# A change to a kernel

A Trainium2 kernel in raw Bass. Each change is traced through the code before it is run; then its result is given, and at the end why.

## The inputs

From the reference program:

~~~python
kernel_name = 'mk_conv_attn_hybrid_d2_conv_nchw256_r4_ddac19'
~~~

The reference program's inputs, by name, type and shape:

~~~text
x: float32 [4, 64, 56, 56]
L0_conv_w1c: float32 [32, 64]
L0_conv_b1c: float32 [32]
L0_conv_w2c: float32 [32, 64]
L0_conv_b2c: float32 [32]
L0_conv_w3c: float32 [64, 64]
L0_conv_b3c: float32 [64]
L0_conv_bn1_g: float32 [32]
L0_conv_bn1_b: float32 [32]
L0_conv_bn1_m: float32 [32]
L0_conv_bn1_v: float32 [32]
L0_conv_cw1: float32 [32, 32]
L0_conv_bn2_g: float32 [32]
L0_conv_bn2_b: float32 [32]
L0_conv_bn2_m: float32 [32]
L0_conv_bn2_v: float32 [32]
L0_conv_cw2: float32 [8, 32]
L0_conv_cw2_b: float32 [8]
L1_attn_att_w: float32 [192]
L1_attn_z_w: float32 [64, 128]
L1_attn_z_b: float32 [64]
L1_attn_r_w: float32 [64, 128]
L1_attn_r_b: float32 [64]
L1_attn_f_w: float32 [64, 128]
L1_attn_f_b: float32 [64]
L1_ffn_Wg: float32 [64, 8]
L1_ffn_bg: float32 [8]
L1_ffn_W1: float32 [8, 64, 256]
L1_ffn_b1: float32 [8, 256]
L1_ffn_W2: float32 [8, 256, 64]
L1_ffn_b2: float32 [8, 64]
~~~

## The kernel

This version passes the check below. Parts that the changes do not touch are left out, as marked.

~~~python
from contextlib import ExitStack
import numpy as np
import concourse.bass as bass
from concourse import mybir
F32 = mybir.dt.float32
F16 = mybir.dt.float16
ALU = mybir.AluOpType
ACT = mybir.ActivationFunctionType
AX = mybir.AxisListType
B, C, H, W = 4, 64, 56, 56
PIX = H * W
PAIRS = B // 2
K, PAD = 7, 3
# ... lines 14 to 16 left out
NQ = 4
ROWS = 8
CH = ROWS * W
NCH = H // ROWS
STEPS = 2 * K
# ... lines 22 to 25 left out
BANK = 512
EPS = 1e-5
def taps(j):
    return j // 2, NQ * (j % 2), NQ if j % 2 == 0 else K - NQ
def columns(parts):
    at, out = 0, {}
# ... lines 32 to 35 left out
CONV_COLS, CONV_N = columns([
    ("w1", PAIRS * 128), ("w2", PAIRS * 128), ("w3", 2 * PAIRS * 128), ("cw1", 128), ("cw2", 32),
    ("pair_mean", 128), ("tap_sum", 32), ("tap_sum_all", 128), ("ident", 128),
# ... lines 39 to 41 left out
def conv_prepare(nc, x, consts, tok_c, cst, tok, x1, x2p, x3st, x3_dram, x3_sent):
    with ExitStack() as ctx:
        def sb(name, shape, dt=F32):
            return ctx.enter_context(nc.sbuf_tensor(name, shape, dt))
        def sem(name):
            return ctx.enter_context(nc.semaphore(name))
        xin = sb("cp_xin", [128, PAIRS, PIX])
        xn = sb("cp_xn", [128, PAIRS, PIX])
# ... lines 50 to 64 left out
        moments = sem("cp_moments")
        grouped = sem("cp_grouped")
        var_ready = sem("cp_var_ready")
# ... lines 68 to 74 stand in the diff
        evac_done = sem("cp_evac_done")
        padded = sem("cp_padded")
        CUTS = (slice(0, 4 * CH), slice(4 * CH, PIX))
# ... lines 78 to 80 left out
        def mat(name, i=0, n=128):
            a = CONV_COLS[name][0] + i * n
            return cst[:, a:a + n]
        with nc.Block() as block:
            @block.sync
            def _(sp):
# ... lines 87 to 92 left out
                for b in range(B):
                    dst = bass.AP(tensor=x3_dram.tensor, offset=b * NH * SP * STAGE,
# ... lines 95 to 98 left out
            def _(pool):
# ... lines 100 to 104 left out
            def _(v):
# ... lines 106 to 124 left out
                v.tensor_scalar(cwt[:, :], mat("cw1"), tmp[:, 1:2], None, ALU.mult).then_inc(bn_ready, 1)
                v.wait_ge(cw_turned, 1)
                v.tensor_copy(mat("cw1"), psx[:, 1, 0, 0:128]).then_inc(cw_copied, 1)
# ... lines 128 to 161 left out
            def _(act):
# ... lines 163 to 165 left out
                for k in range(NCH):
                    act.wait_ge(conv_done, k + 1)
                    ps = psx[:, k % 2, :, 0:CH]
                    rows = slice(PAD + k * ROWS, PAD + (k + 1) * ROWS)
# ... lines 170 to 179 left out
            def _(pe):
                pe.wait_ge(c_in, 16)
                pe.wait_ge(bn_ready, 1)
                pe.transpose(psx[:, 1, 0, 0:128], cwt[:, :], mat("ident")).then_inc(cw_turned, 1)
                pe.wait_ge(moments, 1)
                pe.matmul(psx[:, 0, 0, 0:4], mat("pair_mean"), mom[:, :, :].rearrange("p t m -> p (t m)"),
                          start=True, stop=True).then_inc(grouped, 1)
                for k in range(NCH):
# ... lines 188 to 191 left out
                    for o, name, i in ((0, "w1", 0), (1, "w2", 0), (2, "w3", 0), (3, "w3", PAIRS)):
                        for t in range(PAIRS):
                            if k == 0 and o == 0:
                                pe.wait_ge(xn_ready, t + 1)
                            part = slice(64 * t, 64 * t + 64)
                            ins = pe.matmul(psx[part, k % 2, o, 0:CH], mat(name, i + t)[:, part],
                                            xn[:, t, k * CH:(k + 1) * CH], start=True, stop=True,
                                            tile_position=(0, 64 * t))
                    ins.then_inc(conv_done, 1)
def conv_main(nc, x, cst, front, win, x3_dram, x3_sent, conv_out, tres_in, last_in):
    with ExitStack() as ctx:
        def sb(name, shape, dt=F32):
            return ctx.enter_context(nc.sbuf_tensor(name, shape, dt))
        def psum(name, shape):
            return ctx.enter_context(nc.psum_tensor(name, shape, F32))
        def sem(name):
            return ctx.enter_context(nc.semaphore(name))
        diff = sb("cm_diff", [128, 2, NQ, CH])
        hid = sb("cm_hid", [128, 2, 2, 2, CH])
        lg = sb("cm_lg", [128, 2, STEPS, CH])
        prod = sb("cm_prod", [128, 2, NQ, CH])
        top = sb("cm_top", [128, CH])
# ... lines 214 to 219 stand in the diff
        ps_lg = psum("cm_ps_lg", [128, BANK])
        ps_acc = psum("cm_ps_acc", [128, 2, BANK])
        ps_den = psum("cm_ps_den", [128, BANK])
# ... lines 223 to 227 left out
        logit_out = sem("cm_logit_out")
# ... lines 229 to 233 left out
        prod_done = sem("cm_prod_done")
        acc_done = sem("cm_acc_done")
        acc_out = sem("cm_acc_out")
# ... lines 237 to 242 stand in the diff
        lanes_done = sem("cm_lanes_done")
        gathered = sem("cm_gathered")
# ... lines 245 to 250 stand in the diff
            return cst[:, a:a + n]
        def vec(name):
            a = CONV_COLS["vec"][0] + VEC[name]
# ... lines 254 to 264 left out
        def stage(i, par, known, j, d):
            back, k = divmod(j - d, STEPS)
            if known is not None and not 0 <= known + back < NCH:
                return None
            return i + back, (par + back) % 2, k
        with nc.Block() as block:
            @block.sync
            def _(sp):
                sp.sem_inc(out_free, 1)
                sp.wait_ge(x3_sent, 64)
                def body(i, par, known):
                    if known is None or known < NCH:
                        if known is None or known >= 2:
                            sp.wait_ge(prod_done, (i - 1) * HALVES)
                        for q in range(NQ):
                            src = bass.AP(tensor=x3_dram.tensor, offset=q + i * (ROWS * WP),
                                          ap=[[SP * STAGE, B * NH], [STAGE, SP], [1, WIN]])
                            sp.dma_start(win[32 * q:32 * q + 32, par, :, :], src).then_inc(win_in[par], 16)
                    if known is None or known >= 2:
                        c = i - 2
                        sp.wait_ge(out_done, c + 1)
                        for r in range(4):
                            dst = bass.AP(tensor=conv_out.tensor, offset=r * PIX + c * CH,
                                          ap=[[C * PIX, B], [SP * PIX, NH], [4 * PIX, 2], [1, CH]])
# ... lines 289 to 291 left out
                    if known == NCH:
                        sp.wait_ge(sub_done, NCH * STEPS)
                        sp.wait_ge(prod_done, (NCH - 1) * HALVES)
                        for t in range(PAIRS):
                            fetch(t, slice(0, PIX - CH), tres_in[t])
# ... lines 297 to 300 left out
                        .then_inc(arrived, 16)
                schedule(sp, body)
                for t in range(PAIRS):
# ... lines 304 to 309 stand in the diff
            def _(v):
                def sub(i, par, j, early):
                    dy, x0, n = taps(j)
                    if not early:
                        v.wait_ge(hid_done, i * HALVES + 2 * (j - 1))
                    a = bass.AP(tensor=front, offset=i * CH, ap=[[PIX + PADDED, 128], [0, n], [1, CH]])
                    b = bass.AP(tensor=front, offset=i * (ROWS * WP) + PIX + dy * WP + x0,
                                ap=[[PIX + PADDED, 128], [1, n], [WP, ROWS], [1, W]])
                    v.tensor_tensor(diff[:, j % 2, 0:n, :].rearrange("p n (r c) -> p n r c", c=W),
                                    a.rearrange("p n (r c) -> p n r c", c=W), b, ALU.subtract).then_inc(sub_done, 1)
                def running(c, par, k):
                    n = 32 * taps(k)[2]
                    v.wait_ge(logit_out, c * STEPS + k + 1)
                    if k == 0:
                        v.tensor_copy(top[:, :], lg[:, par, k, :]).then_inc(run_done, 1)
                    else:
                        v.wait_ge(run_done, c * STEPS + k)
# ... lines 327 to 333 left out
                def shift(c, par, k):
                    n = 32 * taps(k)[2]
                    if k == 0:
                        v.wait_ge(topb_done, c + 1)
# ... lines 338 to 346 stand in the diff
                    for hs in range(2):
                        if not (known_c == 0 and k == 0):
                            v.wait_ge(acc_done, c * HALVES + 2 * k + hs - 1)
                        wv = win[:, par, 4 * hs:4 * hs + 4, dy * WP:(dy + ROWS) * WP] \
                            .rearrange("p s (r c) -> p s r c", c=WP)[:, :, :, x0:x0 + W]
                        ev = lg[:, par, k, :].unsqueeze(1).broadcast_to([128, 4, CH])
                        v.tensor_tensor(prod[:, hs, :, :].rearrange("p s (r c) -> p s r c", c=W), wv,
                                        ev.rearrange("p s (r c) -> p s r c", c=W), ALU.mult).then_inc(prod_done, 1)
# ... lines 355 to 363 stand in the diff
                    for j in range(STEPS):
                        at = stage(i, par, known, j, -1)
                        if at:
                            sub(*at, early=(known == 0 and at[2] < 2 and j < 2))
                        at = stage(i, par, known, j, STEPS + SHIFT_D)
                        if at:
                            shift(*at)
                        at = stage(i, par, known, j, 2)
                        if at:
                            running(*at)
                        back = stage(i, par, known, j, STEPS + SUM_D)
                        if back:
# ... lines 376 to 383 stand in the diff
            def _(act):
                def front(i, par, j):
                    n = taps(j)[2]
                    act.wait_ge(sub_done, i * STEPS + j + 1)
                    act.activation(diff[:, j % 2, 0:n, :], diff[:, j % 2, 0:n, :], ACT.Relu).then_inc(relu_done, 1)
                def hidden(i, par, j, known):
                    n = taps(j)[2]
                    for a in range(2):
                        m = min(2, n - 2 * a)
                        act.wait_ge(hid_done, i * HALVES + 2 * j + a + 1)
                        if not (known == 0 and j < 2):
                            act.wait_ge(logit_done, i * STEPS + j - 1)
                        act.activation(hid[:, j % 2, a, 0:m, :], ps_hid[:, a, 0:m, 0:CH], ACT.Relu,
                                       bias=vec("t2")).then_inc(hrelu_done, 1)
                def exponent(c, par, k):
                    n = 32 * taps(k)[2]
                    act.wait_ge(shift_done, c * STEPS + k + 1)
                    act.activation(lg[0:n, par, k, :], lg[0:n, par, k, :], ACT.Exp).then_inc(exp_done, 1)
                def logits(c, par, k, known_c):
                    n = 32 * taps(k)[2]
                    act.wait_ge(logit_done, c * STEPS + k + 1)
                    if known_c is None or known_c >= 2:
                        act.wait_ge(acc_done, (c - 2) * HALVES + 2 * k + 2)
                    act.activation(lg[0:n, par, k, :], ps_lg[0:n, 0:CH], ACT.Identity,
                                   bias=vec("cw2b")[0:n]).then_inc(logit_out, 1)
                def gather(c):
                    act.wait_ge(run_done, (c + 1) * STEPS)
                    for q in range(1, NQ):
                        ins = act.copy(tq[:, q - 1, :], top[32 * q:32 * q + 32, :])
                    ins.then_inc(gathered, 1)
                def scatter(c):
                    if not (isinstance(c, int) and c == 0):
                        act.wait_ge(shift_done, c * STEPS)
                    act.wait_ge(top_done, (c + 1) * TOPS)
                    for q in range(NQ):
                        ins = act.copy(topb[32 * q:32 * q + 32, :], tq[:, 0, :])
                    ins.then_inc(topb_done, 1)
                def body(i, par, known):
                    for j in range(STEPS):
                        at = stage(i, par, known, j, -1)
                        if at:
                            front(*at)
                        at = stage(i, par, known, j, 0)
                        if at:
                            hidden(*at, known)
# ... lines 429 to 437 stand in the diff
                        at = stage(i, par, known, j, 1)
                        if at:
                            logits(*at, known_c=at[0] if known is not None else None)
                        at = stage(i, par, known, j, 2)
                        if at and j == 1:
                            gather(at[0])
                        if j == SUM_D - 1 and (known is None or known >= 2):
                            act.wait_ge(acc_done, (i - 1) * HALVES)
                            act.wait_ge(out_free, i - 1)
                            act.copy(dsum[:, :], ps_den[:, 0:CH])
                            act.copy(cout[:, :, :], ps_acc[:, :, 0:CH]).then_inc(acc_out, 1)
# ... lines 449 to 451 left out
            def _(pe):
                def hidden(i, par, j, known):
                    n = taps(j)[2]
                    pe.wait_ge(relu_done, i * STEPS + j + 1)
                    for a in range(2):
                        m = min(2, n - 2 * a)
                        if not (known == 0 and j == 0):
                            pe.wait_ge(hrelu_done, i * HALVES + 2 * j + a - 1)
                        for b in range(m):
# ... lines 461 to 474 stand in the diff
                            pe.wait_ge(hrelu_done, c * HALVES + 2 * k + q // 2 + 1)
                        ins = pe.matmul(ps_lg[32 * q:32 * q + 32, 0:CH], mat("cw2", 32), hid[:, k % 2, q // 2, q % 2, :],
                                        start=True, stop=True, tile_position=(0, 32 * q))
# ... lines 478 to 484 stand in the diff
                    pe.wait_ge(exp_done, c * STEPS + k + 1)
                    pe.matmul(ps_den[32 * r:32 * r + 32, 0:CH], mat("tap_sum", 32), lg[:, par, k, :],
                              start=(k < NQ), stop=(k >= STEPS - NQ), tile_position=(0, 32 * r))
                    for hs in range(2):
                        pe.wait_ge(prod_done, c * HALVES + 2 * k + hs + 1)
                        for r in range(4):
                            ins = pe.matmul(ps_acc[32 * r:32 * r + 32, hs, 0:CH], mat("tap_sum", 32),
                                            prod[:, hs, r, :], start=(k == 0), stop=(k == STEPS - 1),
                                            tile_position=(0, 32 * r))
                        ins.then_inc(acc_done, 1)
                def body(i, par, known):
                    for j in range(STEPS):
# ... lines 497 to 510 stand in the diff
                schedule(pe, body)
TT = 128
NT = -(-PIX // TT)
LAST = PIX - (NT - 1) * TT
GROUP = 4
NG = -(-NT // GROUP)
E, HID = 8, 256
HT = E * HID // 128
# ... lines 519 to 525 stand in the diff
    ("w1", E * HID), ("w2", HT * C), ("b1", HT), ("b2", EP), ("wg", 2 * E), ("bg", 2 * E), ("rank", 2 * E),
    ("spread", 2 * EP * 128)])
TVEC = {n: i for i, n in enumerate(["keep", "one", "wa", "wb", "wc", "bz", "br", "bf"])}
def tokens_of_front(front):
    return front[:, 0:PAIRS * PIX].rearrange("p (t n) -> p t n", t=PAIRS)
def second_window(win):
# ... lines 532 to 539 stand in the diff
    return range(GROUP * g, min(NT, GROUP * (g + 1)))
def attention(nc, tok, tres, xa, xhat, xT, xs, vh, vl, wa, attn, tres_in, last_in, t1_dram, in_t):
    with ExitStack() as ctx:
        def sb(name, shape, dt=F32):
            return ctx.enter_context(nc.sbuf_tensor(name, shape, dt))
        def psum(name, shape):
            return ctx.enter_context(nc.psum_tensor(name, shape, F32))
        def sem(name):
            return ctx.enter_context(nc.semaphore(name))
        QT = CH // NORM
        RO = QT * NCH
        PER_SLOT = 3
        DEN_AT, TURN_AT, PROJECT_AT = 5, 10, 11
# ... lines 553 to 555 left out
        mpart = sb("at_mpart", [NORM, QT, NCH])
        mtop = sb("at_mtop", [NORM, QT])
        mrow = sb("at_mrow", [QT, NORM], F16)
        proj = sb("at_proj", [128, 2, 128])
        vbias = sb("at_vbias", [128, 1])
        rden = sb("at_rden", [128, CH])
# ... lines 562 to 567 left out
        hi = [attn[:, B - PAIRS + t, :].bitcast(F16)[:, 0:PIX] for t in range(PAIRS)]
        lo = [attn[:, B - PAIRS + t, :].bitcast(F16)[:, PIX:2 * PIX] for t in range(PAIRS)]
# ... lines 570 to 606 left out
        den_done = sem("at_den_done")
        attn_out = sem("at_attn_out")
        def mat(name, i=0, n=128):
            a = TOK_COLS[name][0] + i * n
            return tok[:, a:a + n]
# ... lines 612 to 628 left out
        def before(b, q, n):
            return (b - 1, NCH + q - n) if isinstance(q, int) and q < n else (b, q - n)
        def first_bank(k):
            return ps_s[:, k % 4 // 2, k % 2, 0:CH]
        with nc.Block() as block:
            @block.sync
            def _(sp):
# ... lines 636 to 638 left out
                def stack(t):
                    sp.wait_ge(stored[t], 16)
                    sp.wait_ge(split, t + 1)
                    for i in range(2):
                        part = slice(64 * i, 64 * i + 64)
                        sp.dma_start(xs[0:64, 2 * t + i, :], hi[t][part, :]).then_inc(spread[t], 16)
                        sp.dma_start(xs[64:128, 2 * t + i, :], lo[t][part, :]).then_inc(spread[t], 16)
                def maxima(b, q):
                    sp.wait_ge(top_half, q + (b * NCH + 1))
                    sp.dma_start(vh[127:128, b, columns_of(q)].rearrange("p (a t) -> p a t", t=NORM),
# ... lines 649 to 661 left out
            def _(pool):
# ... lines 663 to 668 left out
            def _(pe):
                def turn(t, g):
                    if t * NG + g >= 2:
                        pe.wait_ge(turned_out, t * NG + g - 1)
                    for n in group_tiles(g):
                        w = tile_tokens(n)
                        ins = pe.transpose(ps_m[0:w, (t * NG + g) % 2, (n % GROUP) * 128:(n % GROUP) * 128 + 128],
                                           tres[:, t, n * TT:n * TT + w], mat("ident"))
                    ins.then_inc(turned, 1)
                def turn_back(t, g):
                    if t * NG + g >= 2:
                        pe.wait_ge(back_out, t * NG + g - 1)
                    for n in group_tiles(g):
                        w = tile_tokens(n)
                        ins = pe.transpose(ps_a[:, (t * NG + g) % 2, (n % GROUP) * TT:(n % GROUP) * TT + w],
                                           xT[0:w, t, n, :], mat("ident")[0:w, 0:w])
# ... lines 685 to 722 left out
                pe.matmul(ps_s[:, 0, 1, 0:1], mat("drop"), vec("wb"), start=True, stop=True).then_inc(folded, 1)
# ... lines 724 to 740 left out
                def denominators(m, k, n, par):
                    pe.wait_ge(sums_out, n + 1)
                    pe.matmul(ps_a[:, par, 0:CH], mat("den"), attn[:, m, columns_of(k)], start=True,
                              stop=True).then_inc(den_done, 1)
                def body(b, q, i, par):
# ... lines 746 to 754 left out
                    for s in range(SL):
# ... lines 756 to 770 left out
                        if s == DEN_AT and step not in ((0, 0), (0, 1)):
                            denominators(*before(b, q, 2), i - 2, par)
                        if s == TURN_AT and b < B:
                            pe.wait_ge(top_done, i + 1)
                            pe.transpose(ps_m[0:QT, 1 - par, 0:NORM], mtop[:, :],
                                         mat("ident")[0:NORM, 0:NORM]).then_inc(top_turned, 1)
# ... lines 777 to 783 left out
                denominators(B - 1, NCH - 1, B * NCH - 1, 1 - B % 2)
            @block.scalar
            def _(act):
# ... lines 787 to 790 left out
                def body(b, q, i, par):
                    step = (b, q) if isinstance(q, int) else None
# ... lines 793 to 796 left out
                    for s in range(SL):
                        if step != (0, 0):
# ... lines 799 to 802 left out
                            elif NP <= s < SL - 1:
                                act.wait_ge(sum_done, n * SL + s - NP + 1)
                            elif s < NP and step != (0, 1):
# ... lines 806 to 812 left out
                def turn_out(t, g):
# ... lines 814 to 816 left out
                    act.copy(xT[0:w, t, tiles[0]:tiles[-1] + 1, :].rearrange("p n c -> p (n c)"),
# ... lines 818 to 821 left out
                def turn_back_out(t, g):
# ... lines 823 to 825 left out
                    act.copy(xhat[:, t, tiles[0] * TT:tiles[0] * TT + n],
# ... lines 827 to 847 left out
            def _(v):
# ... lines 849 to 860 left out
                def add(t):
                    v.wait_ge(tres_in[t], 32)
                    early, late = slice(0, PIX - CH), slice(PIX - CH, PIX)
# ... lines 864 to 895 left out
                for i in range(2):
                    part = slice(64 * i, 64 * i + 64)
                    for d in range(2):
                        ins = v.tensor_scalar(proj[part, i, 64 * d:64 * d + 64], mat("drop")[part, 0:64],
                                              vec("wc")[part], None, ALU.mult)
                link(ins)
                for i in range(2):
                    part = slice(64 * i, 64 * i + 64)
                    v.tensor_copy(proj[part, i, 63:64], vec("wa")[part])
# ... lines 905 to 920 left out
                ones(0)
                ones(1).then_inc(ready, 1)
# ... lines 923 to 929 stand in the diff
                    v.reciprocal(rden[:, :], ps_a[:, par, 0:CH]).then_inc(attn_out, 1)
                def multiply(m, k, n):
                    v.wait_ge(attn_out, n + 2)
                    v.tensor_tensor(attn[:, m, columns_of(k)], attn[:, m, columns_of(k)], rden[:, :],
                                    ALU.mult).then_inc(divided, 1)
                def body(b, q, i, par):
                    step = (b, q) if isinstance(q, int) else None
                    for e in range(RO):
                        if b < B:
                            v.wait_ge(rough_done, i * RO + e + 1)
                            v.tensor_reduce(mpart[:, e // NCH, e % NCH:e % NCH + 1], ps_m[0:NORM, (e + par) % 2, 0:CH],
                                            AX.X, ALU.max).then_inc(rough_max, 1)
                        if e == PER_SLOT * LAG and step not in ((0, 0), (0, 1)):
                            block_out(*before(b, q, 2), i - 2, par)
                        if e == RO // 2 and step == (0, 1):
                            second_half(1)
                    if b < B:
# ... lines 947 to 949 left out
                        if step != (0, 0):
                            v.wait_ge(top_in, i * 16)
# ... lines 952 to 958 stand in the diff
                        multiply(*before(b, q, 2), i - 2)
# ... lines 960 to 966 stand in the diff
        def sb(name, shape, dt=F32):
            return ctx.enter_context(nc.sbuf_tensor(name, shape, dt))
        def sem(name):
            return ctx.enter_context(nc.semaphore(name))
# ... lines 971 to 978 left out
        wt = sb("wt", [128, PAIRS, PIX], F16)
# ... lines 980 to 990 left out
        part = sb("ge_part", [128, EP, CH])
# ... lines 992 to 1035 left out
        wide_done = sem("ge_wide_done")
        wide_out = sem("ge_wide_out")
# ... lines 1038 to 1042 left out
        def mat(name, i=0, n=128):
            cols, tile = (FFN_COLS, ffn) if name in FFN_COLS else (TOK_COLS, tok)
            a = cols[name][0] + i * n
            return tile[:, a:a + n]
# ... lines 1047 to 1065 left out
        with nc.Block() as block:
            @block.sync
            def _(sp):
                sp.dma_start(ffn[:, :], ffn_c).then_inc(ffn_in, 16)
                sp.dma_start(tres[:, 1, :], t1_dram[1]).then_inc(in_t[1], 16)
                for t in range(PAIRS):
                    sp.wait_ge(split, t + 1)
                    for i in range(2):
                        part_i = slice(64 * i, 64 * i + 64)
                        sp.dma_start(own16[t][0:64, i, :], hi[t][part_i, :]).then_inc(stacked[t], 16)
                        sp.dma_start(own16[t][64:128, i, :], lo[t][part_i, :]).then_inc(stacked[t], 16)
                def body(b, k, u, before):
                    sp.wait_ge(res_done, u + 1)
                    i = b % 2
                    sp.dma_start(bass.AP(tensor=out.tensor, offset=b * C * PIX + k * CH, ap=[[PIX, C], [1, CH]]),
# ... lines 1081 to 1084 left out
            def _(pe):
                def gate(t, k, j):
# ... lines 1087 to 1090 left out
                    for i in range(2):
                        pe.matmul(ps[64 * i:64 * i + 64, n % 4, 0:CH], mat("wx", 2 * j + i, C), xhat[:, t, at],
                                  start=True, stop=False, tile_position=(0, 64 * i))
                    for i in range(2):
                        ins = pe.matmul(ps[64 * i:64 * i + 64, n % 4, 0:CH], wa[:, j * C:(j + 1) * C],
                                        attn[:, 2 * t + i, at], start=False, stop=True, tile_position=(0, 64 * i))
                    ins.then_inc(gate_done, 1)
                def turn(t, g):
# ... lines 1099 to 1102 left out
                    elif t > 0:
                        pe.wait_ge(w_out, t * NG)
                    for n in group_tiles(g):
                        w = tile_tokens(n)
                        ins = pe.transpose(ps_n[0:w, g % 2, (n % GROUP) * 128:(n % GROUP) * 128 + 128],
                                           tres[:, t, n * TT:n * TT + w], mat("ident"))
                    ins.then_inc(turned, 1)
                def turn_back(t, g):
# ... lines 1111 to 1113 left out
                    for n in group_tiles(g):
                        w = tile_tokens(n)
                        ins = pe.transpose(ps_n[:, g % 2, (n % GROUP) * TT:(n % GROUP) * TT + w],
                                           xT[0:w, t, n, :], mat("ident")[0:w, 0:w])
                    ins.then_inc(back, 1)
                def logits(t):
                    pe.wait_ge(back_out, (t + 1) * NG)
                    for n in range(NT):
                        w = tile_tokens(n)
                        ins = pe.matmul(ps_n[0:w, 1, 16 * n:16 * n + 16], xhat[:, t, n * TT:n * TT + w],
                                        mat("wg", 0, 2 * E), start=True, stop=True)
                    ins.then_inc(logits_done, 1)
# ... lines 1126 to 1171 left out
                def body(b, k, u, before):
# ... lines 1173 to 1183 left out
                    def weights(ep):
                        if before or ep >= 1:
                            pe.wait_ge(wide_out, u * EP + ep)
                        s = (b % 2) * EP + ep
                        pe.matmul(ps_w[:, 0:CH], spread16[:, s * 128:(s + 1) * 128], wt[:, b // 2, columns_of(k)],
                                  start=True, stop=True).then_inc(wide_done, 1)
# ... lines 1190 to 1193 left out
                    for j in range(HT):
# ... lines 1195 to 1199 left out
                        elif before:
                            outer(HT - 2 + j, u - 1, True)
                        if j == HP2 + 2 and before:
                            fold(before[0], u - 1)
                        if b == 0:
                            aside(k, j)
                def fold(b, u):
                    i = b % 2
                    pe.wait_ge(sum_done, u * 3 + 3)
                    pe.matmul(ps_t[64 * i:64 * i + 64, 0:CH], mat("fold", 0, C), total[:, 1, :], start=True,
                              stop=True, tile_position=(0, 64 * i)).then_inc(total_done, 1)
# ... lines 1211 to 1218 left out
            def _(act):
# ... lines 1220 to 1227 left out
                def turn_out(t, g):
# ... lines 1229 to 1231 left out
                    act.copy(xT[0:w, t, tiles[0]:tiles[-1] + 1, :].rearrange("p n c -> p (n c)"),
# ... lines 1233 to 1236 left out
                def turn_back_out(t, g):
                    at, n = tokens_of(g)
                    act.wait_ge(back, t * NG + g + 1)
                    act.copy(xhat[:, t, at:at + n], ps_n[:, g % 2, 0:n]).then_inc(back_out, 1)
                def first_half(t):
                    act.wait_ge(back_out, (t + 1) * NG)
                    act.copy(hi[t], xhat[:, t, :]).then_inc(hi_done, 1)
# ... lines 1244 to 1246 left out
                def weights_half(t, g):
                    at, n = tokens_of(g)
                    act.wait_ge(w_turned, t * NG + g + 1)
                    act.copy(wt[0:16, t, at:at + n], ps_n[0:16, g % 2, 0:n]).then_inc(w_half, 1)
                act.wait_ge(ffn_in, 16)
                act.copy(w1h[:, :], mat("w1", 0, E * HID)).then_inc(cast, 1)
                act.copy(spread16[:, :], mat("spread", 0, 2 * EP * 128)).then_inc(cast, 1)
# ... lines 1254 to 1287 left out
                def body(b, k, u, before):
                    for j in range(HT):
                        n = order(j // HP2)[j % HP2][0]
                        act.wait_ge(h_done, u * HT + j + 1)
                        if before or j >= NHB:
                            act.wait_ge(o_done, u * EP + j // HP2 - 1)
                        act.activation(hid[:, j % NHB, :], ps[:, hidden_bank(b, j), 0:CH], ACT.Gelu,
                                       bias=mat("b1", n, 1)).then_inc(gelu_done, 1)
# ... lines 1296 to 1300 left out
            def _(v):
# ... lines 1302 to 1335 left out
                def biased(t):
                    v.wait_ge(logits_done, t + 1)
                    for a, w in ((0, NT - 1), (NT - 1, NT)):
                        p = TT if a == 0 else LAST
                        bg = mat("bg", 0, 2 * E)[0:p].unsqueeze(1).broadcast_to([p, w - a, 2 * E])
# ... lines 1341 to 1346 left out
                def largest(i, out):
                    rank = mat("rank", 0, E).unsqueeze(1).broadcast_to([128, R, E])
                    link(v.tensor_reduce(best[:, i, :], lg[:, :, :], AX.X, ALU.max))
                    link(v.tensor_tensor(eq[:, :, :], lg[:, :, :], wide_best(i), ALU.is_equal))
# ... lines 1351 to 1361 stand in the diff
                    v.wait_ge(exp_done, t + 1)
                    link(v.tensor_scalar(best[:, 3, :], best[:, 2, :], 1.0, None, ALU.add))
                    link(v.reciprocal(best[:, 0, :], best[:, 3, :]))
# ... lines 1365 to 1378 left out
                for k in range(NCH):
                    residual_of_gates(0, k)
                    if k == 2:
                        v.wait_ge(cast, 1)
                        v.tensor_tensor(w1l[:, :], mat("w1", 0, E * HID), w1h[:, :], ALU.subtract).then_inc(w1l_done, 1)
# ... lines 1384 to 1388 left out
                residual_of_gates(1, 2)
                normalize(0)
# ... lines 1391 to 1398 stand in the diff
                    weights_out(0, g)
                def aside(k, ep):
# ... lines 1401 to 1408 left out
                    if (k, ep) == (3, 3):
                        biased(1)
# ... lines 1411 to 1419 stand in the diff
                        if (k, ep) == at:
                            for g in groups:
                                weights_out(1, g)
                def body(b, k, u, before):
                    for ep in range(EP):
                        v.wait_ge(wide_done, u * EP + ep + 1)
                        if before or ep >= 1:
                            v.wait_ge(part_done, u * EP + ep)
                        v.tensor_copy(wide[:, :], ps_w[:, 0:CH]).then_inc(wide_out, 1)
                        v.wait_ge(o_done, u * EP + ep + 1)
                        v.wait_ge(wide_out, u * EP + ep + 1)
                        if ep == 1 and before:
                            residual(*before, u - 1)
                        if before:
                            v.wait_ge(sum_done, u * 3)
                        v.scalar_tensor_tensor(out=part[:, ep, :], in0=ps_o[:, ep % 2, 0:CH], scalar=mat("b2", ep, 1),
# ... lines 1436 to 1447 left out
            def _(pool):
# ... lines 1449 to 1457 left out
                def body(b, k, u, before):
                    pool.wait_ge(part_done, u * EP + 2)
                    pool.tensor_tensor(total[:, 0, :], part[:, 0, :], part[:, 1, :], ALU.add).then_inc(sum_done, 1)
                    pool.wait_ge(part_done, u * EP + 3)
                    pool.wait_ge(sum_done, u * 3 + 1)
                    pool.tensor_tensor(total[:, 0, :], total[:, 0, :], part[:, 2, :], ALU.add).then_inc(sum_done, 1)
                    pool.wait_ge(part_done, u * EP + 4)
                    pool.wait_ge(sum_done, u * 3 + 2)
                    if before:
                        pool.wait_ge(total_done, u)
                    pool.tensor_tensor(total[:, 1, :], total[:, 0, :], part[:, 3, :], ALU.add).then_inc(sum_done, 1)
# ... lines 1469 to 1471 left out
def token_constants(w):
# ... lines 1473 to 1477 left out
        at = cols[name][0] + i * a.shape[1]
# ... lines 1479 to 1491 left out
    den = np.zeros((128, 128), f)
    den[C - 1] = den[2 * C - 1] = 1.0
    put("den", den)
# ... lines 1495 to 1513 left out
    v[:, TVEC["one"]] = np.tile(np.arange(C) == C - 1, 2)
# ... lines 1515 to 1522 left out
def build(nc, x, conv_c, tok_c, ffn_c, out):
    x3_dram = nc.dram_tensor("x3_dram", (B * NH, SP, STAGE), F32).ap()
    conv_out = nc.dram_tensor("conv_out", (B, C, PIX), F32).ap()
    t1_dram = nc.dram_tensor("t1_dram", (PAIRS, 128, PIX), F32).ap()
    with ExitStack() as whole:
        def sb(name, shape):
            return whole.enter_context(nc.sbuf_tensor(name, shape, F32))
        def sems(name, n):
            return [whole.enter_context(nc.semaphore(f"{name}{i}")) for i in range(n)]
        front = sb("front", [128, PIX + PADDED])
# ... lines 1533 to 1540 left out
        with nc.sbuf_tensor("cst", [128, CONV_N], F32) as cst:
            x3st = win_flat[:, 0:2 * STAGE].rearrange("p (s n) -> p s n", s=2)
            conv_prepare(nc, x, conv_c, tok_c, cst, tok, front[:, 0:PIX], front[:, PIX:PIX + PADDED], x3st, x3_dram,
# ... lines 1544 to 1548 left out
        with nc.sbuf_tensor("attn", [128, B, PIX], F32) as attn:
            with nc.sbuf_tensor("vh", [128, B, PIX], F16) as vh, nc.sbuf_tensor("vl", [128, B, PIX], F16) as vl:
# ... lines 1551 to 1557 left out
        at = CONV_COLS[name][0] + i * a.shape[1]
# ... lines 1559 to 1583 left out
    put("tap_sum", np.tile(np.eye(32, dtype=f), (4, 1)))
    put("tap_sum_all", np.tile(np.eye(32, dtype=f), (4, 4)))
# ... lines 1586 to 1610 left out
~~~

## The check

Each version is built for the chip and then run in the instruction-level simulator with its race detector on. The run must end, and the outputs must be finite and agree with the reference within bounds. A version can fail by a data race, a semaphore race, a deadlock, NaN or inf, wrong values, a read of memory that it has not written, or a refusal by the build. The simulator fills memory that was never written with NaN and refuses most reads of bytes that still belong to an earlier tile.

## Change 1, to the kernel above

~~~diff
--- before.py
+++ after.py
@@ -68,7 +68,6 @@
         rstd_ready = sem("cp_rstd_ready")
         xn_ready = sem("cp_xn_ready")
         bn_ready = sem("cp_bn_ready")
-        cw_scaled = sem("cp_cw_scaled")
         cw_turned = sem("cp_cw_turned")
         cw_copied = sem("cp_cw_copied")
         conv_done = sem("cp_conv_done")
@@ -214,6 +213,9 @@
         topb = sb("cm_topb", [128, CH])
         tq = sb("cm_tq", [32, 3, CH])
         dsum = sb("cm_dsum", [128, CH])
+        QCH = CH // NQ
+        rden_q = sb("cm_rden_q", [128, QCH])
+        rden_d = sb("cm_rden_d", [128, NQ, QCH])
         rden = sb("cm_rden", [128, CH])
         cout = sb("cm_cout", [128, 2, CH])
         ps_hid = psum("cm_ps_hid", [128, 2, 2, BANK])
@@ -237,6 +239,9 @@
         den_done = sem("cm_den_done")
         den_out = sem("cm_den_out")
         rden_done = sem("cm_rden_done")
+        rden_placed = sem("cm_rden_placed")
+        wide_done = sem("cm_wide_done")
+        wide_out = sem("cm_wide_out")
         out_done = sem("cm_out_done")
         out_sent = sem("cm_out_sent")
         out_free = sem("cm_out_free")
@@ -245,6 +250,7 @@
         topb_done = sem("cm_topb_done")
         TOPS = 3
         SHIFT_D, EXP_D, SUM_D = 3, 4, 5
+        DEN_AT = SUM_D + 1
         HALVES = 2 * STEPS
         def mat(name, n=128):
             a = CONV_COLS[name][0]
@@ -304,6 +310,8 @@
                     fetch(t, slice(PIX - CH, PIX), last_in[t])
             @block.gpsimd
             def _(pool):
+                pool.memset(rden_d[:, :, :], 0.0).then_inc(lanes_done, 1)
+                pool.wait_ge(lanes_done, 1)
                 for a in range(2):
                     pool.memset(lg[96:128, a, 1::2, :], 0.0).then_inc(lanes_done, 1)
             @block.vector
@@ -338,9 +346,9 @@
                     v.tensor_tensor(lg[0:n, par, k, :], lg[0:n, par, k, :], topb[0:n, :],
                                     ALU.subtract).then_inc(shift_done, 1)
                 def product(c, par, k, known_c):
-                    dy, x0, n = taps(k)
+                    dy, x0, _ = taps(k)
                     if known_c == 0 and k == 0:
-                        v.wait_ge(lanes_done, 2)
+                        v.wait_ge(lanes_done, 3)
                     if k == 0:
                         v.wait_ge(win_in[par], window_count(c, par, known_c))
                     v.wait_ge(exp_done, c * STEPS + k + 1)
@@ -355,9 +363,7 @@
                 def window_count(c, par, known_c):
                     return 64 * (c // 2 + 1) if known_c is not None else (c - par) * 32 + 64
                 def output(c):
-                    v.wait_ge(den_out, c + 1)
-                    v.reciprocal(rden[:, :], rden[:, :]).then_inc(rden_done, 1)
-                    v.wait_ge(rden_done, c + 1)
+                    v.wait_ge(wide_out, c + 1)
                     v.tensor_tensor(cout[:, :, :], cout[:, :, :], rden[:, :].unsqueeze(1).broadcast_to([128, 2, CH]),
                                     ALU.mult).then_inc(out_done, 1)
                 def body(i, par, known):
@@ -376,8 +382,11 @@
                             product(*back, known_c=back[0] if known is not None else None)
                         if at and j == 1:
                             across(at[0])
-                        if j == SUM_D + 2 and (known is None or known >= 2):
+                        if j == DEN_AT + 3 and (known is None or known >= 2):
                             output(i - 2)
+                        if j == DEN_AT and (known is None or known >= 2):
+                            v.wait_ge(den_out, i - 1)
+                            v.reciprocal(rden_q[:, :], rden_q[:, :]).then_inc(rden_done, 1)
                 sub(0, 0, 0, True)
                 schedule(v, body)
             @block.scalar
@@ -429,9 +438,20 @@
                         at = stage(i, par, known, j, 3)
                         if at and j == 2:
                             scatter(at[0])
-                        if j == SUM_D + 1 and (known is None or known >= 2):
+                        if j == DEN_AT and (known is None or known >= 2):
                             act.wait_ge(den_done, i - 1)
-                            act.copy(rden[:, :], ps_lg[:, 0:CH]).then_inc(den_out, 1)
+                            act.copy(rden_q[:, :], ps_lg[:, 0:QCH]).then_inc(den_out, 1)
+                        if j == DEN_AT + 1 and (known is None or known >= 2):
+                            act.wait_ge(rden_done, i - 1)
+                            if known == 2:
+                                act.wait_ge(lanes_done, 1)
+                            for q in range(NQ):
+                                part = slice(32 * q, 32 * q + 32)
+                                ins = act.copy(rden_d[part, q, :], rden_q[part, :])
+                            ins.then_inc(rden_placed, 1)
+                        if j == DEN_AT + 2 and (known is None or known >= 2):
+                            act.wait_ge(wide_done, i - 1)
+                            act.copy(rden[:, :], ps_lg[:, 0:CH]).then_inc(wide_out, 1)
                         at = stage(i, par, known, j, STEPS + EXP_D)
                         if at:
                             exponent(*at)
@@ -461,14 +481,20 @@
                             ins = pe.matmul(ps_hid[:, a, b, 0:CH], mat("cw1"), diff[:, j % 2, 2 * a + b, :],
                                             start=True, stop=True)
                         ins.then_inc(hid_done, 1)
-                def logits(c, par, k, known_c, den_chunk):
-                    if not (known_c == 0 and k == 0):
-                        pe.wait_ge(logit_out, c * STEPS + k)
-                    if den_chunk is not None:
-                        pe.wait_ge(acc_out, den_chunk + 1)
-                        pe.matmul(ps_lg[:, 0:CH], mat("tap_sum_all"), dsum[:, :], start=True,
-                                  stop=True).then_inc(den_done, 1)
-                        pe.wait_ge(den_out, den_chunk + 1)
+                def denominators(c):
+                    pe.wait_ge(acc_out, c + 1)
+                    for q in range(NQ):
+                        ins = pe.matmul(ps_lg[32 * q:32 * q + 32, 0:QCH], mat("tap_sum", 32),
+                                        dsum[:, q * QCH:(q + 1) * QCH], start=True, stop=True,
+                                        tile_position=(0, 32 * q))
+                    ins.then_inc(den_done, 1)
+                    pe.wait_ge(den_out, c + 1)
+                def widened(c):
+                    pe.wait_ge(rden_placed, c + 1)
+                    pe.matmul(ps_lg[:, 0:CH], mat("tap_sum_all"), rden_d[:, :, :].rearrange("p q n -> p (q n)"),
+                              start=True, stop=True).then_inc(wide_done, 1)
+                    pe.wait_ge(wide_out, c + 1)
+                def logits(c, k):
                     n = taps(k)[2]
                     for q in range(n):
                         if q % 2 == 0:
@@ -478,7 +504,7 @@
                     ins.then_inc(logit_done, 1)
                 def sums(c, par, k, known_c):
                     if k == 0 and known_c == 0:
-                        pe.wait_ge(lanes_done, 2)
+                        pe.wait_ge(lanes_done, 3)
                     if k == 0 and known_c != 0:
                         pe.wait_ge(acc_out, c)
                     r = k % NQ
@@ -497,14 +523,16 @@
                         at = stage(i, par, known, j, 0)
                         if at:
                             hidden(*at, known)
-                        den = i - 2 if j == SUM_D + 1 and (known is None or known >= 2) else None
                         at = stage(i, par, known, j, 1)
+                        if at and not (at[2] == 0 and isinstance(at[0], int) and at[0] == 0):
+                            pe.wait_ge(logit_out, at[0] * STEPS + at[2])
+                        if known is None or known >= 2:
+                            if j == DEN_AT:
+                                denominators(i - 2)
+                            if j == DEN_AT + 2:
+                                widened(i - 2)
                         if at:
-                            logits(*at, known_c=at[0] if known is not None else None, den_chunk=den)
-                        elif den is not None:
-                            pe.wait_ge(acc_out, den + 1)
-                            pe.matmul(ps_lg[:, 0:CH], mat("tap_sum_all"), dsum[:, :], start=True,
-                                      stop=True).then_inc(den_done, 1)
+                            logits(at[0], at[2])
                         at = stage(i, par, known, j, STEPS + SUM_D)
                         if at:
                             sums(*at, known_c=at[0] if known is not None else None)
@@ -519,7 +547,6 @@
 EP = E // 2
 BACK = 13
 NORM = 112
-NN = PIX // NORM
 TOK_COLS, TOK_N = columns([
     ("ident", 128), ("drop", 128), ("wx", 3 * 128), ("wa", 3 * C), ("den", 128), ("fold", C), ("tvec", 12)])
 FFN_COLS, FFN_N = columns([
@@ -532,8 +559,6 @@
     return win[:, 1, :, :].rearrange("p s n -> p (s n)")[:, 0:PAIRS * PIX].rearrange("p (t n) -> p t n", t=PAIRS)
 def columns_of(k):
     return slice(k * CH, (k + 1) * CH) if isinstance(k, int) else bass.ds(k * CH, CH)
-def column_of(k):
-    return slice(k, k + 1) if isinstance(k, int) else bass.ds(k, 1)
 def tile_tokens(n):
     return TT if n < NT - 1 else LAST
 def group_tiles(g):
@@ -923,7 +948,7 @@
                 def block_out(m, k, n, par):
                     v.wait_ge(sum_done, n * SL + SL)
                     v.tensor_copy(attn[:, m, columns_of(k)], ps_a[:, par, 0:CH]).then_inc(sums_out, 1)
-                def divide(m, k, n, par):
+                def divide(n, par):
                     v.wait_ge(den_done, n + 1)
                     if not (isinstance(n, int) and n == 0):
                         v.wait_ge(divided, n)
@@ -952,7 +977,7 @@
                         v.tensor_copy(mrow[:, :], ps_m[0:QT, 1 - par, 0:NORM]).then_inc(top_half, 1)
                     divides = step not in ((0, 0), (0, 1))
                     if divides:
-                        divide(*before(b, q, 2), i - 2, par)
+                        divide(i - 2, par)
                     if b < B - 1:
                         query_rest(b + 1, q, i + NCH, ps_m[:, par, 0:CH])
                     if divides:
@@ -960,7 +985,7 @@
                 steps(v, body)
                 last = (B - 1, NCH - 1, B * NCH - 1)
                 block_out(*last, 1 - B % 2)
-                divide(*last, 1 - B % 2)
+                divide(last[2], 1 - B % 2)
                 multiply(*last)
 def gates_and_experts(nc, tok, ffn_c, wa, xhat, xT, attn, tres, in_t, t1_dram, out):
     with ExitStack() as ctx:
@@ -1351,11 +1376,11 @@
                     link(v.tensor_tensor(eq[:, :, :], eq[:, :, :], rank, ALU.mult))
                     link(v.tensor_reduce(best[:, 3, :], eq[:, :, :], AX.X, ALU.max))
                     link(v.tensor_tensor(out, eq[:, :, :], wide_best(3), ALU.is_equal))
-                def first_expert(t):
+                def first_expert():
                     largest(0, one1[:, :, :])
                     link(v.scalar_tensor_tensor(out=lg[:, :, :], in0=one1[:, :, :], scalar=-3.0e38, in1=lg[:, :, :],
                                                 op0=ALU.mult, op1=ALU.add))
-                def second_expert(t):
+                def second_expert():
                     largest(1, eq[:, :, :])
                     v.tensor_tensor(best[:, 1, :], best[:, 1, :], best[:, 0, :], ALU.subtract).then_inc(diff_done, 1)
                 def weights(t):
@@ -1391,8 +1416,8 @@
                 for k in range(3, NCH):
                     residual_of_gates(1, k)
                 biased(0)
-                first_expert(0)
-                second_expert(0)
+                first_expert()
+                second_expert()
                 weights(0)
                 v.wait_ge(wt_zero, 1)
                 for g in range(NG):
@@ -1411,9 +1436,9 @@
                     if (k, ep) == (4, 0):
                         second_half(1)
                     if (k, ep) == (4, 1):
-                        first_expert(1)
+                        first_expert()
                     if (k, ep) == (4, 2):
-                        second_expert(1)
+                        second_expert()
                     if (k, ep) == (5, 0):
                         weights(1)
                     for at, groups in (((5, 2), (0, 1)), ((5, 3), (2, 3)), ((6, 1), (4, 5)), ((6, 2), (6,))):
~~~

### Trace

1. The hunks in order.
 - `cw_scaled` is dropped in `conv_prepare`.
 - New SBUF: `rden_q` [128,112], `rden_d` [128,4,112], with `QCH` = 448/4 = 112.
 - New semaphores: `rden_placed`, `wide_done`, `wide_out`. New constant: `DEN_AT` = 6.
 - Pool gets a memset of `rden_d` and a wait, so `lanes_done` ends at 3.
 - `product` waits for 3 and drops `n`.
 - `output` waits `wide_out` and loses its reciprocal. It moves from j=7 to j=9, and the reciprocal of `rden_q` sits at j=6.
 - ACT: copy of `ps_lg` to `rden_q` at j=6, four copies to `rden_d` at j=7, copy of `ps_lg` to `rden` at j=8.
 - PE: `denominators` at j=6, `widened` at j=8, `logits(c, k)`; `sums` waits for 3.
 - The rest: `NN`, `column_of` and unused parameters of `divide`, `first_expert`, `second_expert` go.

2. Removed names. `cwt` is signalled by `.then_inc(bn_ready, 1)` and PE waits `bn_ready`, so no printed line uses `cw_scaled`. Lines 128 to 161 are not printed. `NN` and `column_of` have no printed use either. `divide` uses only `n` and `par`; `first_expert` and `second_expert` never read `t`; all printed calls match. In `product`, the body uses 4 and `hs`, never `n`.

3. Arithmetic. `dsum` row 32r+s holds the partial for taps with k%4=r. `tap_sum` is a 32-identity stacked four times, so matmul q writes `ps_lg[32q+s, m]` = the sum over r of `dsum[32r+s, 112q+m]`. After the reciprocal, `rden_d[part q, q, :]` holds it and the other blocks are zero. `tap_sum_all` is the 4×4 tiled identity, so row 32a+s, column 112q+m receives `rden_q[32q+s, m]` plus zeros. That equals the reciprocal of the old full denominator, laid out over all 128 rows.

4. Operands. The four denominator matmuls have K=128, M=32, N=112, output partitions 32q and `tile_position=(0, 32 * q)`, which agree. Each has `start=True`. The Trainium skill's PSUM page says the clear covers the bank on the written quadrants only, so they do not disturb one another; nothing accumulates anyway. The widened matmul has N=448, inside a 512-column bank. ACT copies are [32,112] to [32,112], starting at partitions 0, 32, 64, 96. Pool touches SBUF only.

5. Is every byte of `rden_d` and `rden_q` written before it is read? `act.copy(rden_q[:, :], ps_lg[:, 0:QCH])` covers 128 rows, all filled by q=0..3. `rden_d` is cleared whole by Pool, then the diagonal blocks are placed. Could the memset land after the placement? For `known == 2`, ACT waits `lanes_done` ≥ 1. `schedule` is not printed, but even if i=2 were dynamic, ACT's j=4 wait on `acc_done` follows PE `sums` of chunk 0, which waits `lanes_done` ≥ 3. The memset precedes either way.

6. Can different increments meet `lanes_done` ≥ 1? Pool waits for 1 itself before it issues the two `lg` memsets, so only the `rden_d` memset makes it 1. The value 3 needs all three. Both former waits for 2 were raised to 3, so the odd-tap lanes of `lg` remain guarded.

7. Deadlock, middle trip, body i, chunk c=i-2.
 - j=4: PE finishes `sums` k=13 of c; ACT waits `acc_done`, copies `dsum`, and increments `acc_out` to i-1.
 - j=6: PE does `hidden`, then waits `logit_out` ≥ 14i+5, given by ACT's logits at j=5. It runs `denominators` and waits `den_out`. ACT at j=6 needs `sub` 7 (Vector, start of its j=6) and `hid_done` for tap 6 (issued by PE before `denominators`). It then copies before its own `logits`, so PE is released.
 - Vector at j=6: `product` k=1 of i-1 needs `exp_done` from ACT j=5 and `acc_done` from k=0 at PE j=5. Then `den_out` ≥ i-1 and the reciprocal.
 - j=7: ACT needs `sub` 8, which waits `hid_done` 28i+14, all of tap 6, and that is done. `rden_done` comes from Vector's j=6 tail. The placement follows.
 - j=8: PE hidden 8, `logit_out` 14i+7 from ACT j=7, `rden_placed`, matmul, wait `wide_out`. ACT at j=8 needs `sub` 9 and hidden 8, both ahead, then copies `rden`.
 - j=9: Vector waits `wide_out`; ACT already passed it without needing Vector's j=9.
 No cycle appears.

8. First trips. Bodies 0 and 1 skip all the new blocks on all engines, through `known >= 2`. The first logits skips its wait only at chunk 0, k=0; if `at[0]` were a register there, the threshold would be 0. In body 2 all counts wanted are i-1=1: `den_out`, `rden_done`, `rden_placed`, `wide_done` and `wide_out` each reach 1 once.

9. Last trips. In body 7, `at` exists at j=0 (chunk 6, k=13) and is None afterwards, so `denominators(5)` at j=6 has no `logit_out` wait. Does it overwrite `ps_lg` while ACT reads it? It waits `acc_out` ≥ 6, incremented by ACT at j=4, behind the j=0 logits read. The skill describes ScalarE as strict FIFO, so that read precedes. Body 8 starts after `wide_out` of chunk 5 was awaited. Counts end at 7.

10. `ps_lg` bank sharing. PE writes `logits`, `denominators`, `logits` (k=5), `logits` (k=6), `widened`, `logits` (k=7). Before each write, PE waits for ACT's previous read: `logit_out`, `den_out`, `logit_out`, `logit_out`, `wide_out`. Vector no longer needs this bank at all. No collision is open.

11. Reuse in the next body.
 - `rden_q`: ACT's next copy comes after its wait on `wide_done` at j=8, and `widened` waited `rden_placed`, so ACT's own j=7 reads, which waited `rden_done`, are complete; Vector's next write waits the next `den_out`.
 - `rden_d`: ACT waited `wide_done` before it moves on.
 - `dsum`: ACT waited `den_done` at j=6, before the next j=4 write.
 - `rden` and `cout`: Vector reads them at j=9, later than before. The removed Vector waits on `den_out` and `rden_done` are replaced by `wide_out`. ACT rewrites `cout` next at j=4 and `rden` at j=8, behind `out_free` ≥ (next i)-1. SP starts that at 1 and its increments follow `out_done`, though lines 289 to 291, where they stand, are not printed. That guard predates `rden`'s write by four steps, so the later read is still covered.

12. Multiple copies, one increment: `ins.then_inc(rden_placed, 1)` sits on the last of four ACT copies in a FIFO engine, and the last of four PE matmuls carries `den_done`; the TensorE page has MATMULs completing in program order.

13. Space. Growth is 448+1792 = 2240 bytes per partition. The total cannot be formed, since lines 1533 to 1540 and the rest of `CONV_COLS` are not printed. PSUM is unchanged: 4+1+2+1 = 8 banks. Semaphores grow by two net.

14. Weighing. No printed line gives a fault. The riskiest new access is `widened` reading `rden_d` and rewriting `ps_lg` between two logits; `pe.wait_ge(rden_placed, c + 1)` closes its read, and the preceding `logit_out` wait with the following `wide_out` wait closes the bank. What remains is unseen space and hidden uses of dropped names. The forecast is a pass.

Verdict before the run: it passes the check (chance of passing: 91 in 100).

### Result

The version passed the check.

## Why change 1 passed

A near version failed with a data race:

~~~text
RaceCondition: Serialization hazard (Pool instruction with Q7 core 0 writing SBUF partitions 96-111 then Pool instruction with Q7 core 6 writing SBUF partitions 96-111): the earlier instruction is Pool instruction #9 and engine Pool is only synchronized with Pool instructions through #7 when the current instruction issues; two Q7 cores both reading, or both writing, the same 16 SBUF partitions at the same time can corrupt data and hang the Pool engine (seen on trn2 hardware). Make the Pool engine wait for the earlier instruction's completion before it issues the current one.
Earlier instruction:
[cut]
~~~

From that version to this one:

~~~diff
--- before.py
+++ after.py
@@ -311,7 +311,8 @@
             @block.gpsimd
             def _(pool):
+                pool.memset(rden_d[:, :, :], 0.0).then_inc(lanes_done, 1)
+                pool.wait_ge(lanes_done, 1)
                 for a in range(2):
                     pool.memset(lg[96:128, a, 1::2, :], 0.0).then_inc(lanes_done, 1)
-                pool.memset(rden_d[:, :, :], 0.0).then_inc(lanes_done, 1)
             @block.vector
             def _(v):
@@ -348,5 +349,5 @@
                     dy, x0, _ = taps(k)
                     if known_c == 0 and k == 0:
-                        v.wait_ge(lanes_done, 2)
+                        v.wait_ge(lanes_done, 3)
                     if k == 0:
                         v.wait_ge(win_in[par], window_count(c, par, known_c))
@@ -444,5 +445,5 @@
                             act.wait_ge(rden_done, i - 1)
                             if known == 2:
-                                act.wait_ge(lanes_done, 3)
+                                act.wait_ge(lanes_done, 1)
                             for q in range(NQ):
                                 part = slice(32 * q, 32 * q + 32)
@@ -504,5 +505,5 @@
                 def sums(c, par, k, known_c):
                     if k == 0 and known_c == 0:
-                        pe.wait_ge(lanes_done, 2)
+                        pe.wait_ge(lanes_done, 3)
                     if k == 0 and known_c != 0:
                         pe.wait_ge(acc_out, c)
~~~

The riskiest place is Pool. `pool.memset(rden_d[:, :, :], 0.0)` starts at partition 0 and covers 128 partitions, so core 6 writes 96-111. `pool.memset(lg[96:128, a, 1::2, :], 0.0)` starts at 96, so core 0 writes 96-111. Cores count from the operand's start partition. By the message's rule, two different cores must not write the same 16 partitions at once.

The near version issued the `lg` memsets first and `rden_d` last, with no wait between. Its message names that order: core 0 on 96-111, then core 6 on 96-111. The earlier instruction, #9, is likely the second `lg` memset, while Pool was synchronized only through #7.

Here `rden_d` goes first and `pool.wait_ge(lanes_done, 1)` holds Pool until it completes. The two `lg` memsets need no wait between them: they write different `a` slices of `lg`, and both start at 96, so each core keeps its partitions. The GPSIMD page gives the ground: a completion gates a semaphore's waiter, and does not hold back the next Pool instruction.

The new order also lets the wait written under `known == 2` ask for 1 instead of 3. The `product` and `sums` waits for 3 cover all three memsets.

On a chip. No chip run of this version is shown, and a pass in the simulator leaves that open.

The trace in hindsight. The forecast was right, but no step closed the risk that the near version hit. Step 6 quotes the Pool wait's effect, "Pool waits for 1 itself", yet uses it only for the semaphore count. Step 4 says "Pool touches SBUF only" and stops before the cores. Step 14 names `widened` as the riskiest access.

Step 10 is false in "Vector no longer needs this bank": the removed Vector line was `v.reciprocal(rden[:, :], rden[:, :])`, in SBUF, and ACT already made the copy from `ps_lg`.

The other numbers recount correctly: 448+1792 = 2240 bytes, 8 banks, thresholds 14i+5, 14i+7 and 28i+14. Steps 2, 11 and 13 left doubts on unprinted lines (dropped names, SP's `out_free` increments, space); the pass settles these for the check.

To carry over. When a change adds a Pool instruction beside others on overlapping partitions, map Q7 cores from each operand's start partition.
